# A change to a kernel

A Trainium2 kernel in raw Bass. Each change is traced through the code before it is run; then its result is given, and at the end why.

## The inputs

From the reference program:

~~~python
kernel_name = 'mk_adj_preln_d1_adj_256_b18c82'
_drawn_inputs = setup_inputs
def setup_inputs(seed: int = 0):
    np.random.seed(seed)
    _w = jnp.asarray
    def _rec_inputs():
        import jax
        import jax.numpy as jnp
        _gk = jax.random.key(seed)
        x = -0.000929 + 1 * jax.random.normal(jax.random.fold_in(_gk, 1), (8192, 256), jnp.float32)
        _w = (1.0 + jnp.arange(8192, dtype=jnp.float32)) ** -0.5
        _w = _w / _w.mean()
        _pij = jnp.clip(0.00195312 * _w[:, None] * _w[None, :], 0.0, 1.0)
        _a = jax.random.uniform(jax.random.fold_in(_gk, 2), (8192, 8192)) < _pij
        _a = jnp.logical_or(_a, jnp.eye(8192, dtype=bool))
        _af = _a.astype(jnp.float32)
        _af = _af * jax.random.uniform(jax.random.fold_in(_gk, 3), (8192, 8192), jnp.float32, 0.05, 1)
        adj = _af
        return x, adj
    x, adj = _rec_inputs()
    def _L0_gnn_setup():
        import jax, jax.numpy as jnp
        import numpy as np
        N = 4096
        IN = 256
        H = 8
        D = 32
        ALPHA = 0.2
        key = jax.random.key(seed)
        ks = jax.random.split(key, 9)
        xav = lambda k, sh: jax.random.normal(k, sh, jnp.float32) * np.float32(np.sqrt(2.0 / (sh[0] + sh[-1])))
        return {'x': jax.random.normal(ks[0], (N, IN), jnp.float32), 'adj_matrix': jax.random.uniform(ks[1], (N, N), jnp.float32), 'W': xav(ks[2], (H * D, IN)), 'We': xav(ks[3], (H, 1)), 'be': jnp.zeros((H,), jnp.float32), 'a_src': xav(ks[4], (H, D)), 'a_dst': xav(ks[5], (H, D)), 'Wr': xav(ks[6], (H * D, IN)), 'br': jnp.zeros((H * D,), jnp.float32)}
    _L0_gnn_all = _L0_gnn_setup()
    _L0_gnn_in = {k: v for k, v in _L0_gnn_all.items() if k in ('W', 'We', 'be', 'a_src', 'a_dst', 'Wr', 'br', )}
    del _L0_gnn_all
    return {
        "x": x,
        "adj": adj,
        "L0_gnn_W": _L0_gnn_in["W"],
        "L0_gnn_We": _L0_gnn_in["We"],
        "L0_gnn_be": _L0_gnn_in["be"],
        "L0_gnn_a_src": _L0_gnn_in["a_src"],
        "L0_gnn_a_dst": _L0_gnn_in["a_dst"],
        "L0_gnn_Wr": _L0_gnn_in["Wr"],
        "L0_gnn_br": _L0_gnn_in["br"],
    }
def setup_inputs(seed=0):
    import zlib
    import numpy as np
    out = dict(_drawn_inputs(seed))
    spreads = {'L0_gnn_be': (0.0, 2.0), 'L0_gnn_br': (0.0, 0.1)}
    factors = {'L0_gnn_We': 2.95, 'L0_gnn_a_src': 2.996}
    for name, (base, spread) in spreads.items():
        noise = np.random.default_rng([zlib.crc32(name.encode()), seed]).standard_normal(out[name].shape)
        drawn = base * np.exp(spread * noise) if base else spread * noise
        out[name] = jnp.asarray(drawn.astype(out[name].dtype))
    for name, factor in factors.items():
        out[name] = (out[name] * factor).astype(out[name].dtype)
    return out
~~~

## The kernel

This version passes the check below. Parts that the changes do not touch are left out, as marked.

~~~python
from contextlib import ExitStack
import numpy as np
import concourse.bass as bass
from concourse import mybir
ALU = mybir.AluOpType
ACT = mybir.ActivationFunctionType
F32 = mybir.dt.float32
U32 = mybir.dt.uint32
I32 = mybir.dt.int32
BF16 = mybir.dt.bfloat16
AX_X = mybir.AxisListType.X
P = 128
N = 8192
IN = 256
H = 8
D = 32
HD = H * D
TILES = N // P
UNITS = TILES // 2
ROW = HD + H
ALPHA = 0.2
EPS = 1e-5
NEG = -1e30
PAD = 8
JBITS = 17
LOW = (1 << JBITS) - 1
GSLOTS = 81
LANES = 4
PIECES = 8
PIECE = N // PIECES
FIRST = 1
HEAD = 9
GROUPS = ((4, (50, 32, 28, 24)),
          (8, (36, 26, 24, 22, 20, 18, 17, 15)),
          (16, (29, 20, 18, 16, 15, 14, 13, 11)),
          (24, (25, 17, 15, 14, 13, 12, 11, 9)),
          (32, (22, 15, 14, 13, 12, 11, 10, 8)),
          (40, (23, 15, 13, 12, 10, 9, 8, 7)),
          (48, (23, 13, 12, 11, 10, 9, 8, 7)),
          (56, (20, 13, 11, 10, 9, 8, 7, 6)))
# ... lines 41 to 47 stand in the diff
KMAX = 8 * (max(DIRECT) // 8 + 1)
VMAX = 8 * max(n for n, _ in SEGS.values())
WIDE = max(len(ks) * (HEAD + 2 * ks[0]) for _, ks in GROUPS)
RANKS = max(len(ks) * (ks[0] + 1) for _, ks in GROUPS)
OUTS = 4
LATE = 3
RES_FIRST = 13
GROUP = 8
HALF = N // 2
QUARTER = N // 4
STEPS = 4 * H
DST_BUFS = 3
TAIL = 51
SMALL_FROM = 50
SMALL = (GSLOTS * ROW - N // 2 - DST_BUFS * QUARTER - 4 * 512) // ROW
MASKED = -2.0 ** 100
# ... lines 64 to 69 stand in the diff
        self.segs, self.power = SEGS[max(a for a in SEGS if a <= t)]
        self.rounds = K // 8 + 1
# ... lines 72 to 78 stand in the diff
        n = self.K - self.act_slots
        cuts = [n * i // self.parts for i in range(self.parts + 1)]
        return list(zip(cuts[:-1], cuts[1:]))
    def slots(self, lo, hi):
        at, n = (self.ring + lo) % self.ring_slots, hi - lo
        first = min(n, self.ring_slots - at)
        return [(lo, at, first)] + ([(lo + first, 0, n - first)] if n > first else [])
    def slot(self, k):
        return self.slots(k, k + 1)[0][1]
class Group:
    def __init__(self, g, t0, ks):
        self.g, self.t0, self.ks, self.n, self.K = g, t0, ks, len(ks), ks[0]
        self.W, self.D = HEAD + 2 * ks[0], ks[0] + 1
        self.first = t0 - FIRST
        self.listed = t0 + self.n - FIRST
def plan():
    sources = [Source(FIRST + i, K, None, None) for i, K in enumerate(DIRECT)]
    units = [Unit(i, K, sources[i], None, None) for i, K in enumerate(DIRECT)]
    groups = []
    for g, (t0, ks) in enumerate(GROUPS):
        group = Group(g, t0, ks)
        groups.append(group)
        for i, K in enumerate(ks):
            sources.append(Source(t0 + i, group.K, group, i))
            units.append(Unit(len(units), K, None, group, i))
    found = [FOUND[u] if u < len(FOUND) else min(len(sources), u + LEAD) for u in range(len(units))]
    for group in groups:
        group.ranked_at = min(u for u in range(len(units)) if found[u] >= group.listed)
# ... lines 107 to 111 left out
    for un in units:
        if un.u == SMALL_FROM:
            at = 0
        un.ring = at
        un.free_at = [owner[un.slot(k)] for k in range(un.K)]
        un.parts_before, un.act_before = part_sums, acts
        for n, (lo, hi) in enumerate(un.dve_parts()):
            for k in range(lo, hi):
                owner[un.slot(k)] = ("part_sum", part_sums + n + 1)
        for k in range(un.K - un.act_slots, un.K):
            owner[un.slot(k)] = ("tile_sum", un.u + 1)
        part_sums += un.parts
        acts += un.act_slots
        at = (at + un.K) % un.ring_slots
        un.gather_seq = issued
        issued += un.K
        if un.u >= LATE:
            units[un.u - LATE].store_seq = issued
            issued += 1
        for group in groups:
            if group.dealt_after == un.u:
                group.deal_seq = issued
                issued += group.n
            if group.loaded_after == un.u:
                group.load_seq = issued
                issued += 1
    for un in units[-LATE:]:
        un.store_seq = issued
# ... lines 140 to 147 stand in the diff
def segments(n, power):
    bounds = [0]
    for s in range(1, n + 1):
        bounds.append(max(bounds[-1] + 8, int(round(N * (s / n) ** power))))
    return bounds
def gat_kernel(nc, x, adj, W, We, be, a_src, a_dst, Wr, br, out):
    table = nc.dram_tensor("table", (N + PAD, ROW), F32, kind="Internal").ap()
    resid = nc.dram_tensor("resid", (N, HD), F32, kind="Internal").ap()
    dst_rows = nc.dram_tensor("dst_rows", (H, N), F32, kind="Internal").ap()
    normed = nc.dram_tensor("normed", (UNITS, P, 2 * IN), F32, kind="Internal").ap()
    with ExitStack() as ctx:
        sources, units, groups, found, steps_taken = plan()
        lists = [nc.dram_tensor(f"lists{group.g}", (group.n * P, group.W), F32, kind="Internal").ap() for group in groups]
        def sb(name, shape, dt=F32):
            return ctx.enter_context(nc.sbuf_tensor(name, shape, dt))
        def sem(name):
            return ctx.enter_context(nc.semaphore(name))
        banks = ctx.enter_context(nc.psum_tensor("banks", [P, 8, 512], F32))
        ps_hnT = banks[:, 0:2, :].rearrange("p u (b n) -> p u b n", b=2)
        ps_hd = banks[:, 2:6, 0:ROW + H].rearrange("p (u b) n -> p u b n", u=2)
        ps_res = banks[:, 4:6, 0:HD]
        ps_dst = banks[:, 6, :]
        ps_w, ps_w2 = banks[:, 6, :], banks[:, 7, :]
        ps_sum = banks[:, 0:2, 0:HD]
        ps_pt = [banks[:, q, :] for q in (2, 3, 6, 7)]
# ... lines 173 to 179 stand in the diff
        eps = sb("eps", [P, 1])
        br_all = sb("br_all", [P, HD])
        be_all = sb("be_all", [P, H])
        we_all = sb("we_all", [P, H])
        seg_base = {(n, w): sb(f"seg_base{n}_{int(10 * w)}", [P, n * 8]) for n, w in sorted({(so.segs, so.power) for so in sources})}
        s_all = sb("s_all", [P, TILES, H])
        flags = sb("flags", [P, TILES])
        flagT = sb("flagT", [TILES, 1])
        flag_row = sb("flag_row", [1, TILES], I32)
        group_row = sb("group_row", [1, TILES // GROUP], I32)
        any_row = sb("any_row", [1, 1], I32)
        adj_sb = sb("adj_sb", [P, 2, N])
        arena = sb("arena", [P, max(GSLOTS * ROW + 4 * WIDE + 2 * IN, 3 * N)])
        gath = arena[:, 0:GSLOTS * ROW].rearrange("p (k r) -> p k r", r=ROW)
        stage, dealt = (arena[:, GSLOTS * ROW + i * 2 * WIDE:GSLOTS * ROW + (i + 1) * 2 * WIDE].rearrange(
            "p (b w) -> p b w", b=2) for i in range(2))
        work = sb("work", [P, max(5 * VMAX + 4 * KMAX, 2 * TILES * D)])
        val8, idx8, jpad, key_lo, key_hi = (work[:, i * VMAX:(i + 1) * VMAX] for i in range(5))
        idx8, jpad, key_lo, key_hi = (w.bitcast(U32) for w in (idx8, jpad, key_lo, key_hi))
        slot_lo, slot_hi = (work[:, 5 * VMAX + i * KMAX:5 * VMAX + (i + 1) * KMAX].bitcast(U32) for i in range(2))
        ahi = sb("ahi", [P, KMAX], U32)
        own = [sb(f"own{i}", [P, HEAD + 2 * K]) for i, K in enumerate(DIRECT)]
        ids = sb("ids", [P, TILES], U32)
        left = [5 * VMAX + 2 * KMAX]
        def spare(width):
            left[0] += width
# ... lines 206 to 227 left out
        def sums_of(u):
            return out_sb[u % OUTS if u < TAIL or u % OUTS < 2 else 2 + u % OUTS]
# ... lines 230 to 258 left out
        h_sb = [work[:, 0:TILES * D], work[:, TILES * D:2 * TILES * D]]
        ot_sb = hx_two[0:D, 0:2, 0:P]
        umax = sb("umax", [P, 2])
        ushift = sb("ushift", [P, 2])
        uleak = sb("uleak", [P, 2])
        nmax = sb("nmax", [P, 2])
        uden2 = sb("uden2", [P, 2, 2])
        uden = sb("uden", [P, 2])
        urec = sb("urec", [P, 2])
        dres = prob[:, 0, 0:HD]
        dout = prob[:, 0, HD:2 * HD]
        at[0] = SMALL * ROW
        first_bias = part(N // 2).bitcast(BF16)
        first_dst = [part(QUARTER) for _ in range(DST_BUFS)]
        first_pt = [part(512) for _ in range(4)]
        assert at[0] <= GSLOTS * ROW
        first_a = adj_sb[:, 1, :]
        first_u = [arena[:, 0:N] if h in (ASIDE_HEAD, ASIDE_HEAD + 2) else adj_sb[:, 0, :] for h in range(H)]
        assert SMALL * ROW >= N
        def own_on_vector(h, r):
            return r % 2 == 1 or h >= ASIDE_HEAD
        def turned_before(h):
            if h == ASIDE_HEAD:
                return None
            return h - 2 if h > ASIDE_HEAD else h - 1
        first_res, first_out = prob[:, 0, 20 * H:20 * H + HD], prob[:, 1, 20 * H:20 * H + HD]
        first_max, first_top, first_leak, first_nmax, first_den, first_rec = (
# ... lines 286 to 292 stand in the diff
            "proj_done", "hd_copied", "s_done", "normed_out0", "normed_out1", "normed_out2", "normed_out3", "hx_in0", "hx_in1", "hx_in2", "res_ps", "res_done",
            "hd_out0", "hd_out1", "res_out0", "res_out1", "res_out2", "dst_ps", "dst_turned", "dst_out", "pad_set", "pad_out", "base_set",
            "lower_set", "consts_set",
            "adj_in00", "adj_in01", "adj_in10", "adj_in11", "maxed", "scanned", "jshift", "masked_keys", "keyed", "sorted_",
            "dec", "decoded", "pre_done", "flag_a", "flag_b",
            "headed", "validated", "counted", "compared", "above_summed", "rank_ps", "rank_picked", "rank_added", "ranked",
            "over_a", "over_b", "over_c",
            "landed0", "landed1", "landed2", "landed3", "z1", "z2", "z3", "z_ready", "exped", "summed_p", "recip",
            "weighted", "part_sum", "tile_sum", "evac",
            "fl_t", "fl_max", "fl_row", "fl_ready", "gr_ready", "act_weighted", "flag_init",
            "d_adj", "d_free", "d_mask", "d_ot", "d_oT", "d_dst0", "d_dst1", "d_w", "d_h0", "d_h1", "d_acc", "d_u1", "d_m1", "d_m2", "d_m", "d_leak", "d_own", "d_src", "d_exp",
            "d_tr", "d_ev", "d_used", "d_pv", "d_sum", "d_rec", "d_fin", "d_res", "d_out")}
        def hold(eng, semaphore, value):
            eng.wait_ge(semaphore, value)
            eng.sem_inc(S["held"], 1)
        def flagged_tiles(eng, body):
            eng.wait_ge(S["any_ready"], 1)
            flagged = eng.value_load(any_row[0:1, 0:1], min_val=0, max_val=1)
            with eng.If(flagged > 0):
                with eng.Fori(0, TILES // GROUP) as gr:
                    some = eng.value_load(group_row[0:1, bass.ds(gr, 1)], min_val=0, max_val=1)
                    with eng.If(some > 0):
                        with eng.Fori(0, GROUP) as r:
                            t = gr * GROUP + r
                            flag = eng.value_load(flag_row[0:1, bass.ds(t, 1)], min_val=0, max_val=1)
                            with eng.If(flag > 0):
                                body(eng, t)
# ... lines 320 to 345 left out
        def _(sp):
# ... lines 347 to 361 left out
            def load_piece(c, n):
                    so, b = sources[c], c % 2
                    cols = slice(n * PIECE, (n + 1) * PIECE)
# ... lines 365 to 369 left out
                    sp.dma_start(adj_sb[:, b, cols], load_adj(so.t)[:, cols]).then_inc(lane, 16)
# ... lines 371 to 386 left out
            sp.dma_start(first_a, load_adj(0)).then_inc(S["t_adj"], 16)
            sp.wait_ge(S["tile_sum"], SMALL_FROM)
            sp.dma_start(first_res, resid[0:P, :]).then_inc(S["t_res"], 16)
            for i in range(STEPS):
                h, r = divmod(i, 4)
                if i >= DST_BUFS:
                    sp.wait_ge(S["t_u"], i - DST_BUFS + 1)
                sp.dma_start(first_dst[i % DST_BUFS], dst_rows[h:h + 1, r * QUARTER:(r + 1) * QUARTER].partition_broadcast(P)[:, 0, :]
                             ).then_inc(S[f"t_dst{i % DST_BUFS}"], 16)
# ... lines 396 to 419 left out
        def _(pool):
# ... lines 421 to 491 left out
            def store(un):
                pool.wait_ge(S["evac"], un.u + 1)
# ... lines 494 to 499 left out
                pool.indirect_dma_start(
                    out[:, :], bass.IndirectOffsetOnAxis(ap=record(un)[:, 0:1].bitcast(U32), axis=0),
                    sums_of(un.u), None,
                    bounds_check=N - 1, oob_is_err=False, compute_op=ALU.add).then_inc(lane, 16)
            def deal(group):
                pool.wait_ge(S["ranked"], group.g + 1)
                for i in range(group.n):
                    lane = turn(group.deal_seq + i)
                    pool.indirect_dma_start(
                        lists[group.g][:, :], bass.IndirectOffsetOnAxis(ap=rank[:, group.g % 2, i:i + 1], axis=0),
                        stage[:, group.g % 2, i * group.W:(i + 1) * group.W], None,
                        bounds_check=group.n * P - 1, oob_is_err=False).then_inc(lane, 16)
            def load_dealt(group):
                landed(pool, group.deal_seq + group.n)
                if group.g == 0:
                    pool.wait_ge(S["dst_out"], 64)
                if group.g >= 2:
                    before = groups[group.g - 2]
                    landed(pool, units[before.first + before.n - 1].store_seq + 1)
                    pool.wait_ge(S["pre_done"], before.first + before.n)
                lane = turn(group.load_seq)
                pool.dma_start(dealt[:, group.g % 2, 0:group.n * group.W].rearrange("p (n w) -> p n w", n=group.n),
                               lists[group.g].rearrange("(n p) w -> p n w", p=P)).then_inc(lane, 16)
            for un in units:
                gather(un)
                if un.u >= LATE:
                    store(units[un.u - LATE])
                for group in groups:
                    if group.dealt_after == un.u:
                        deal(group)
                    if group.loaded_after == un.u:
                        load_dealt(group)
# ... lines 532 to 537 stand in the diff
            v = nc.vector
            for c in range(2):
                dve.wait_ge(S["wt_done"], c + 1)
                v.tensor_copy(w_all[:, c, 0:HD], ps_w[:, 0:HD])
                v.tensor_copy(w_all[:, c, 272:528], ps_w[:, HD:2 * HD])
                v.tensor_copy(w_all[:, c, HD:HD + 16], ps_w2[:, 0:16]).then_inc(S["wt_copied"], 1)
            dve.sem_inc(S["x_free"], 4)
            dve.wait_ge(S["small_in"], 48)
            def normalize(u, q):
                i = u // 4 if isinstance(u, int) else u >> 2
                dve.wait_ge(S[f"x_in{q}"], 16 * i + 16)
                for b in range(2):
                    last = v.bn_stats(stat[:, q, b, :], x_sb[:, q, b, :])
                last.then_inc(S["bn_done"], 1)
                hold(dve, S["bn_done"], u + 1)
                for b in range(2):
                    last = v.bn_aggr(mv[:, q, b, :], stat[:, q, b, :])
                last.then_inc(S["mv_done"], 1)
                dve.wait_ge(S["sd_done"], u + 1)
                v.reciprocal(rstd[:, q, :], sdev[:, q, :]).then_inc(S["rstd_done"], 1)
                dve.wait_ge(S["rstd_done"], u + 1)
                if not isinstance(u, int) or u >= 2:
                    dve.wait_ge(S["hnT_ps"], u - 1)
                for b in range(2):
                    last = v.tensor_scalar(hn[:, q % 2, b, :], x_sb[:, q, b, :], mv[:, q, b, 0:1],
                                           rstd[:, q, b:b + 1], ALU.subtract, ALU.mult)
                last.then_inc(S["hn_done"], 1)
            def add_biases(u, q):
                dve.wait_ge(S["hd_copied"], u + 1)
                v.tensor_copy(sd_all[:, bass.ts(u, 2), :], hd_sb[:, q % 2, :, HD:ROW])
                v.tensor_tensor(s_all[:, bass.ts(u, 2), :], hd_sb[:, q % 2, :, ROW:ROW + H],
                                be_all[:, :].unsqueeze(1).to_broadcast([P, 2, H]), ALU.add).then_inc(S["s_done"], 1)
# ... lines 570 to 586 left out
            def keys(c):
# ... lines 588 to 592 left out
                v.scalar_tensor_tensor(out=jpad[:, 0:VN], in0=idx8[:, 0:VN], scalar=float(1 << JBITS),
                                       in1=seg_base[so.segs, so.power][:, :], op0=ALU.mult, op1=ALU.add
# ... lines 595 to 666 left out
            def count(group):
# ... lines 668 to 680 left out
                v.tensor_reduce(degree[:, 0:n], va, AX_X, ALU.add).then_inc(S["counted"], 1)
# ... lines 682 to 685 left out
                v.tensor_reduce(above_sum[:, 0:D], above[:, 0:n * D].rearrange("p (n d) -> p d n", n=n), AX_X, ALU.add
                                ).then_inc(S["above_summed"], 1)
            def place(group):
# ... lines 689 to 695 left out
                v.tensor_reduce(rank_f[:, 0:n], av, AX_X, ALU.add).then_inc(S["rank_added"], 1)
# ... lines 697 to 704 left out
            def softmax_step(un, m):
# ... lines 706 to 709 left out
                if m == 0:
                    landed(dve, un.gather_seq + K)
                    dve.wait_ge(S["pre_done"], u + 1)
                    for k, at, n in un.slots(0, K):
                        last = v.tensor_tensor(zv[:, k:k + n, :], zv[:, k:k + n, :], gath[:, at:at + n, HD:ROW], ALU.add)
# ... lines 715 to 726 left out
                elif m == 5:
                    dve.wait_ge(S["exped"], u + 1)
                    v.tensor_reduce(rsum[:, :], prh, AX_X, ALU.add).then_inc(S["summed_p"], 1)
                elif m == 6:
                    dve.wait_ge(S["summed_p"], u + 1)
                    v.reciprocal(rinv[:, b, :], rsum[:, :]).then_inc(S["recip"], 1)
            def weight(un):
                dve.wait_ge(S["exped"], un.u + 1)
                for lo, hi in un.dve_parts():
                    for k, at, n in un.slots(lo, hi):
                        gv = gath[:, at:at + n, 0:HD].rearrange("p k (h d) -> p k h d", d=D)
                        pb = prob[:, un.u % 2, k * H:(k + n) * H].rearrange("p (k h) -> p k h", h=H)
                        last = v.tensor_tensor(gv, gv, pb.unsqueeze(3).to_broadcast([P, n, H, D]), ALU.mult)
                    last.then_inc(S["weighted"], 1)
            def evacuate(un):
                u = un.u
                dve.wait_ge(S["tile_sum"], u + 1)
                dve.wait_ge(S["recip"], u + 1)
                if u >= OUTS:
                    landed(dve, units[u - OUTS].store_seq + 1)
                v.tensor_tensor(sums_of(u).rearrange("p (h d) -> p h d", d=D),
                                ps_sum[:, u % 2, :].rearrange("p (h d) -> p h d", d=D),
                                rinv[:, u % 2, :].unsqueeze(2).to_broadcast([P, H, D]), ALU.mult).then_inc(S["evac"], 1)
            def first_scores(i):
                h, r = divmod(i, 4)
                b, cols = h % 2, slice(r * QUARTER, (r + 1) * QUARTER)
                u, w = first_u[h][:, cols], first_dst[i % DST_BUFS]
                if i == 0:
                    dve.wait_ge(S["t_adj"], 16)
# ... lines 756 to 763 stand in the diff
                    if before is None:
                        dve.wait_ge(S["tile_sum"], len(units))
                    elif before >= 0:
                        dve.wait_ge(S["t_tr"], before * 16 + 4 * r + 4)
                    v.tensor_scalar(u, first_a[:, cols], we_all[:, h:h + 1], s_all[:, 0, h:h + 1], ALU.mult, ALU.add
                                    ).then_inc(S["t_own_v"], 1)
# ... lines 770 to 776 stand in the diff
                    v.tensor_reduce(first_top[:, b:b + 1], first_max, AX_X, ALU.max).then_inc(S["t_m1"], 1)
                    dve.wait_ge(S["t_m1"], h + 1)
                    v.scalar_tensor_tensor(out=first_leak[:, b:b + 1], in0=first_top[:, b:b + 1], scalar=ALPHA,
                                           in1=first_top[:, b:b + 1], op0=ALU.mult, op1=ALU.max).then_inc(S["t_m2"], 1)
                    dve.wait_ge(S["t_m2"], h + 1)
                    v.tensor_scalar(first_nmax[:, b:b + 1], first_leak[:, b:b + 1], -1.0, None, ALU.mult
                                    ).then_inc(S["t_m"], 1)
                v.scalar_tensor_tensor(out=u, in0=u, scalar=ALPHA, in1=u, op0=ALU.mult, op1=ALU.max
                                       ).then_inc(S["t_leak"], 1)
            def first_finish(h):
                b = h % 2
                dve.wait_ge(S["t_exp"], 4 * h + 4)
                v.tensor_reduce(first_den[:, b:b + 1], first_sum[:, b, :], AX_X, ALU.add).then_inc(S["t_sum"], 1)
                dve.wait_ge(S["t_sum"], h + 1)
                v.reciprocal(first_rec[:, b:b + 1], first_den[:, b:b + 1]).then_inc(S["t_rec"], 1)
                if h == 0:
                    dve.wait_ge(S["t_res"], 16)
                dve.wait_ge(S["t_rec"], h + 1)
                dve.wait_ge(S["t_oT"], h + 1)
                v.scalar_tensor_tensor(out=first_out[:, h * D:(h + 1) * D], in0=ps_out[:, b, :],
                                       scalar=first_rec[:, b:b + 1], in1=first_res[:, h * D:(h + 1) * D],
                                       op0=ALU.mult, op1=ALU.add).then_inc(S["t_fin"], 1)
            def first_step(i):
                if i < STEPS:
                    first_scores(i)
                if i % 4 == 1 and i >= 9:
                    first_finish(i // 4 - 2)
            def flag_columns():
                dve.wait_ge(S["fl_t"], 1)
                v.tensor_reduce(flagT[:, :], ps_flag[0:TILES, 0:P], AX_X, ALU.max).then_inc(S["fl_max"], 1)
            def flag_rows():
                dve.wait_ge(S["fl_row"], 1)
                v.tensor_scalar(flag_row[:, :], ps_flag_row[0:1, 0:TILES], 0.0, None, ALU.is_gt).then_inc(S["fl_ready"], 1)
                dve.wait_ge(S["fl_ready"], 1)
                v.tensor_reduce(group_row[:, :], flag_row[:, :].rearrange("p (g r) -> p g r", r=GROUP), AX_X, ALU.max
                                ).then_inc(S["gr_ready"], 1)
                dve.wait_ge(S["gr_ready"], 1)
                v.tensor_reduce(any_row[:, :], group_row[:, :], AX_X, ALU.max).then_inc(S["any_ready"], 1)
            done_finds = 1
            for un in units[:TAIL]:
# ... lines 817 to 825 left out
                c = done_finds if done_finds < found[un.u] else None
                steps = 0 if c is None else 2 * sources[c].rounds
                if c is not None:
                    find(c)
                for m in range(max(steps, 4)):
                    if m < steps:
                        sort_step(c, m)
                    if m < 4:
                        softmax_step(un, m)
                if c is not None:
                    decode(c)
                    done_finds += 1
                if un.u:
                    evacuate(units[un.u - 1])
                for group in groups:
                    if group.placed_at == un.u:
                        place(group)
                for m in range(4, 7):
                    softmax_step(un, m)
                weight(un)
                for group in groups:
                    if group.ranked_at == un.u and not group.at_once:
                        count(group)
            for un in units[TAIL:]:
                for m in range(4):
                    softmax_step(un, m)
# ... lines 852 to 861 stand in the diff
                for m in range(4, 7):
                    softmax_step(un, m)
                weight(un)
# ... lines 865 to 870 stand in the diff
            def dense_tile(dve, t):
                    n = dve.snap(done)
                    dve.wait_ge(S["d_adj"], n * 16 + 16)
                    v.tensor_scalar(bias_m, a_t, 0.0, NEG, ALU.is_le, ALU.mult).then_inc(S["d_mask"], 1)
                    hold(dve, S["d_mask"], n + 1)
                    def scores(g, h, b):
                        u = [u_sb[b][:, r * HALF:(r + 1) * HALF] for r in range(2)]
                        def leak(r):
                            v.scalar_tensor_tensor(out=u[r], in0=u[r], scalar=ALPHA, in1=u[r],
                                                   op0=ALU.mult, op1=ALU.max).then_inc(S["d_leak"], 1)
                        hold(dve, S["d_pv"], g + 1)
                        v.tensor_scalar(u[0], a_t[:, 0:HALF], we_all[:, bass.ds(h, 1)],
                                        s_all[:, bass.ds(t, 1), bass.ds(h, 1)].rearrange("p a h -> p (a h)"),
                                        ALU.mult, ALU.add).then_inc(S["d_own"], 1)
                        for r in range(2):
                            dve.wait_ge(S[f"d_dst{r}"], n * (16 * H) + (h * 16 + 16))
                            w = dst_bc[:, r * HALF:(r + 1) * HALF]
                            v.tensor_tensor(w, w, bias_m[:, r * HALF:(r + 1) * HALF], ALU.add).then_inc(S["d_w"], 1)
                        for r in range(2):
                            hold(dve, S["d_src"] if r else S["d_own"], g + 1)
                            hold(dve, S["d_w"], g * 2 + (r + 1))
                            v.tensor_tensor_reduce(u[r], u[r], dst_bc[:, r * HALF:(r + 1) * HALF], 1.0, -3e38,
                                                   ALU.add, ALU.max, umax[:, r:r + 1]).then_inc(S["d_u1"], 1)
                        dve.wait_ge(S["d_u1"], g * 2 + 3)
                        leak(0)
                        dve.wait_ge(S["d_u1"], g * 2 + 4)
# ... lines 897 to 905 left out
                    def finish(g, h, b):
                        dve.wait_ge(S["d_exp"], g * 2 + 2)
                        v.tensor_tensor(uden[:, b:b + 1], uden2[:, b, 0:1], uden2[:, b, 1:2], ALU.add
# ... lines 909 to 913 left out
                        v.scalar_tensor_tensor(out=dout[:, bass.ts(h, D)], in0=ps_out[:, b, :],
                                               scalar=urec[:, b:b + 1], in1=dres[:, bass.ts(h, D)],
                                               op0=ALU.mult, op1=ALU.add).then_inc(S["d_fin"], 1)
# ... lines 917 to 931 left out
        def _(act):
# ... lines 933 to 981 left out
            def exps(un):
                u, K, b = un.u, un.K, un.u % 2
                act.wait_ge(S["z_ready"], u + 1)
                if u >= 2:
                    act.wait_ge(S["act_weighted"], units[u - 1].act_before)
                s.activation(prob[:, b, 0:K * H], pre[:, b, 0:K * H], ACT.Exp).then_inc(S["exped"], 1)
                act.wait_ge(S["exped"], u + 1)
                for k in range(K - un.act_slots, K):
# ... lines 990 to 1020 left out
            def first_exp(h, r):
                act.wait_ge(S["t_leak"], 4 * h + r + 1)
                act.wait_ge(S["t_m"], h + 1)
                u = first_u[h][:, r * QUARTER:(r + 1) * QUARTER]
# ... lines 1025 to 1032 left out
            def first_step(i):
                h, r = divmod(i, 4)
                if h:
                    if r == 0:
                        first_exp(h - 1, 0)
                    if r < 3:
                        first_exp(h - 1, r + 1)
                    if r == 0 and h >= 2:
                        first_sums_out(h - 2)
                    for q in range(4 * r, 4 * r + 4):
                        seen = (h - 1) * 16 + q + 1
                        act.wait_ge(S["t_tr"], seen)
                        if seen > 4:
                            act.wait_ge(S["t_used"], seen - 4)
                        s.activation(first_pt[q % 4], ps_pt[q % 4], ACT.Copy).then_inc(S["t_ev"], 1)
                if h < H and r == (1 if h else 3):
                    if h == 0:
                        landed(act, units[TAIL - 1].store_seq + 1)
                        act.wait_ge(S["over_c"], len(groups))
                        act.wait_ge(S["flag_b"], TILES - FIRST)
                        for b in range(2):
                            act.wait_ge(S[f"hd_out{b}"], 16 * (UNITS // 2))
                    if h >= 2:
                        act.wait_ge(S["t_used"], (h - 1) * 16)
                    act.dma_start(h_sb[h % 2][:, :].rearrange("p (c d) -> p c d", d=D),
                                  table[PAD:PAD + N, h * D:(h + 1) * D].rearrange("(c p) d -> p c d", p=P)
                                  ).then_inc(S[f"t_h{h % 2}"], 16)
                if h < H and not own_on_vector(h, r):
                    if i == 0:
                        act.wait_ge(S["t_adj"], 16)
                        act.wait_ge(S["scanned"], segs_before[-1] + sources[-1].segs)
                    cols = slice(r * QUARTER, (r + 1) * QUARTER)
                    s.activation(first_u[h][:, cols], first_a[:, cols], ACT.Identity, scale=we_all[:, h:h + 1],
                                 bias=s_all[:, 0, h:h + 1]).then_inc(S["t_own"], 1)
            prepare(units[0])
            for un in units:
                late = un.u + 1 < len(units) and (un.steps or units[un.u + 1].place == 0)
                if un.u + 1 < len(units) and not late:
                    prepare(units[un.u + 1])
                for i in un.steps:
                    first_step(i)
                exps(un)
                if late:
                    prepare(units[un.u + 1])
                if un.u and RES_FIRST + un.u - 1 < TILES:
                    residual(RES_FIRST + un.u - 1)
            for i in range(steps_taken, STEPS + 4):
                first_step(i)
# ... lines 1081 to 1133 left out
        def _(pe):
# ... lines 1135 to 1186 left out
            def tile_sums(un):
                u, K = un.u, un.K
                if u >= 2:
                    pe.wait_ge(S["evac"], u - 1)
# ... lines 1191 to 1196 left out
                if not un.act_slots:
# ... lines 1198 to 1200 left out
                for n in range(un.act_slots):
                    k = K - un.act_slots + n
# ... lines 1203 to 1226 left out
            def first_step(i):
                h, r = i // 4 - 1, i % 4
                if h < 0:
                    return
                hv = h_sb[h % 2][:, :].rearrange("p (c d) -> p c d", d=D)
                def turn_back(g):
                    pe.wait_ge(S["t_ot"], g + 1)
                    m.transpose(ps_out[:, g % 2, :], ot_sb[:, g % 2, :], ident[0:D, 0:D]).then_inc(S["t_oT"], 1)
                def weighted(q):
                    if q == 0:
                        pe.wait_ge(S[f"t_h{h % 2}"], 16 * (h // 2 + 1))
                    pe.wait_ge(S["t_ev"], h * 16 + q + 1)
                    for j in range(4):
                        last = m.matmul(ps_acc[:, h % 2, :], hv[:, 4 * q + j, :], first_pt[q % 4][:, j * P:(j + 1) * P],
                                        start=(q == 0 and j == 0), stop=(q == 15 and j == 3))
                    last.then_inc(S["t_used"], 1)
                pe.wait_ge(S["t_exp"], 4 * h + r + 1)
                for q in range(4 * r, 4 * r + 4):
                    for j in range(4):
                        last = m.transpose(ps_pt[q % 4][:, j * P:(j + 1) * P],
                                           first_u[h][:, (4 * q + j) * P:(4 * q + j + 1) * P], ident[:, :])
                    last.then_inc(S["t_tr"], 1)
                    if q == 1 and h:
                        turn_back(h - 1)
                    if q >= 2:
                        weighted(q - 2)
                if r == 3:
                    weighted(14)
                    weighted(15)
                    if h == H - 1:
                        turn_back(h)
            for un in units:
                for group in groups:
                    if group.at_once and group.ranked_at == un.u:
                        ranks(group)
                ahead = units[un.u + 1].steps if un.u >= TAIL and un.u + 1 < len(units) else []
                if un.u == TAIL:
                    for i in un.steps:
                        first_step(i)
                for i in ahead:
                    first_step(i)
                tile_sums(un)
                if RES_FIRST + un.u < TILES:
                    residual(RES_FIRST + un.u)
# ... lines 1271 to 1286 stand in the diff
            pe.reg_mov(done, 0)
            def dense_tile(pe, t):
                    n = pe.snap(done)
                    def turn_back(g, b):
                        hold(pe, S["d_ot"], g + 1)
                        m.transpose(ps_out[:, b, :], ot_sb[:, b, :], ident[0:D, 0:D]).then_inc(S["d_oT"], 1)
                    def head(h, b, landed, first=False):
                        g = n * H + h
                        pe.wait_ge(S[f"d_h{b}"], n * (16 * H // 2) + landed)
                        hv = h_sb[b][:, :].rearrange("p (c d) -> p c d", d=D)
                        def weighted(q):
                            pe.wait_ge(S["d_ev"], g * 16 + (q + 1))
                            for r in range(4):
                                last = m.matmul(ps_acc[:, b, :], hv[:, 4 * q + r, :],
                                                pt_sb[q % 4][:, r * P:(r + 1) * P], start=(q == 0 and r == 0),
                                                stop=(q == 15 and r == 3))
                            return last.then_inc(S["d_used"], 1)
                        for q in range(16):
                            if q % 8 == 0:
                                pe.wait_ge(S["d_exp"], g * 2 + (q // 8 + 1))
                            for r in range(4):
                                last = m.transpose(ps_pt[q % 4][:, r * P:(r + 1) * P],
                                                   u_sb[b][:, (4 * q + r) * P:(4 * q + r + 1) * P], ident[:, :])
                            last.then_inc(S["d_tr"], 1)
                            if q == 1 and not first:
                                turn_back(g - 1, 1 - b)
                            if q >= 2:
# ... lines 1314 to 1347 left out
~~~

## The check

Each version is built for the chip and then run in the instruction-level simulator with its race detector on. The run must end, and the outputs must be finite and agree with the reference within bounds. A version can fail by a data race, a semaphore race, a deadlock, NaN or inf, wrong values, a read of memory that it has not written, or a refusal by the build. The simulator fills memory that was never written with NaN and refuses most reads of bytes that still belong to an earlier tile.

## Change 1, to the kernel above

~~~diff
--- before.py
+++ after.py
@@ -41,7 +41,7 @@
 DIRECT = (75, 61, 58)
 SEGS = {1: (35, 2.3), 2: (26, 2.0), 3: (19, 2.0), 4: (17, 1.9), 8: (14, 2.1), 14: (12, 1.8), 16: (9, 2.0), 24: (9, 2.1), 32: (7, 2.0),
         48: (7, 1.6)}
-FOUND = (5, 7, 10, 12, 15, 16, 18, 20, 21, 22)
+FOUND = (5, 8, 11, 14, 16, 17, 18, 20, 21, 22)
 LEAD = 13
 GMAX = max(len(ks) for _, ks in GROUPS)
 KLIST = max(ks[0] for _, ks in GROUPS)
@@ -64,6 +64,7 @@
 PACE = 9.0
 ASIDE_HEAD = 5
 HOOKED = 6
+MASKED_ASIDE = 22
 class Source:
     def __init__(self, t, K, group, place):
         self.t, self.K, self.group, self.place = t, K, group, place
@@ -72,7 +73,7 @@
 class Unit:
     def __init__(self, u, K, source, group, place):
         self.u, self.K, self.source, self.group, self.place = u, K, source, group, place
-        self.act_slots = 0 if u >= TAIL else K // 2 if K < 18 else 10 if K < 20 or K > 38 else 14 if K < 32 else 16
+        self.act_slots = K // 3 if u >= TAIL else K // 2 if K < 18 else 10 if K < 20 or K > 38 else 14 if K < 32 else 16
         self.ring_slots = SMALL if u >= SMALL_FROM else GSLOTS
         self.parts = 2 if K < 30 else 3 if K < 40 else 8
     def dve_parts(self):
@@ -140,8 +141,8 @@
         issued += 1
     passed, taken = 0.0, 0
     for un in units:
-        passed += 1.35 * (un.K + 1) if un.u >= TAIL else 0.0
-        un.steps = range(taken, min(STEPS, int(passed / PACE)))
+        passed += (1.35 * (un.K + 1) if un.u >= TAIL else 0.0) + (2 * PACE if un.u == TAIL else 0.0)
+        un.steps = range(taken, min(4 * ASIDE_HEAD, int(passed / PACE)))
         taken = max(taken, un.steps.stop)
     assert taken <= 4 * ASIDE_HEAD
     return sources, units, groups, found, taken
@@ -173,7 +174,7 @@
         ps_acc = banks[0:D, 4:6, 0:P]
         ps_out = banks[:, 4:6, 256:256 + D]
         ps_rank, ps_above = banks[:, 2, :], banks[:, 3, :]
-        ps_flag, ps_flag_row = banks[:, 4, 384:512], banks[:, 5, 384:512]
+        ps_flag, ps_flag_row = banks[:, 0, :], banks[:, 1, :]
         ident = sb("ident", [P, P])
         ones = sb("ones", [P, P])
         w_all = sb("w_all", [P, 2, 528])
@@ -286,7 +287,7 @@
             own[0][:, lo:hi] for lo, hi in ((0, 4), (4, 6), (6, 8), (8, 10), (10, 12), (12, 14)))
         first_sum = own[0][:, 16:24].rearrange("p (b r) -> p b r", b=2)
         S = {n: sem(n) for n in (
-            "t_adj", "t_res", "t_dst0", "t_dst1", "t_dst2", "t_h0", "t_h1", "t_bias", "t_own", "t_own_v", "t_w", "t_u", "t_leak", "t_m1", "t_m2", "t_m",
+            "t_adj", "t_res", "t_dst0", "t_dst1", "t_dst2", "t_h0", "t_h1", "t_bias", "t_masked", "t_own", "t_own_v", "t_w", "t_u", "t_leak", "t_m1", "t_m2", "t_m",
             "t_exp", "t_tr", "t_ev", "t_used", "t_ot", "t_oT", "t_sum", "t_rec", "t_fin", "t_out", "any_ready",
             "ones_set", "held", "ident_set", "blk_zero", "blk_in", "w_in", "small_in", "wt_done", "wt_copied",
             "x_in0", "x_in1", "x_in2", "x_in3", "x_free", "bn_done", "mv_done", "sd_done", "eps_set", "rstd_done", "hn_done", "hnT_ps", "hnT_done",
@@ -532,6 +533,12 @@
             for un in units[-LATE:]:
                 store(un)
             landed(pool, units[-1].store_seq + 1)
+            pool.wait_ge(S["t_bias"], 1)
+            for i in range(MASKED_ASIDE, STEPS):
+                r, w = i % 4, first_dst[i % DST_BUFS]
+                pool.wait_ge(S[f"t_dst{i % DST_BUFS}"], 16 * (i // DST_BUFS + 1))
+                nc.gpsimd.tensor_tensor(w, w, first_bias[:, r * QUARTER:(r + 1) * QUARTER], ALU.add
+                                        ).then_inc(S["t_masked"], 1)
             pool.sem_inc(S["d_free"], 1)
         @block.vector
         def _(dve):
@@ -756,8 +763,10 @@
                     dve.wait_ge(S["tile_sum"], SMALL_FROM)
                     v.tensor_scalar(first_bias, first_a, 0.0, MASKED, ALU.is_le, ALU.mult).then_inc(S["t_bias"], 1)
                     dve.wait_ge(S["t_bias"], 1)
-                dve.wait_ge(S[f"t_dst{i % DST_BUFS}"], 16 * (i // DST_BUFS + 1))
-                v.tensor_tensor(w, w, first_bias[:, cols], ALU.add).then_inc(S["t_w"], 1)
+                if i < MASKED_ASIDE:
+                    dve.wait_ge(S[f"t_dst{i % DST_BUFS}"], 16 * (i // DST_BUFS + 1))
+                if i < MASKED_ASIDE:
+                    v.tensor_tensor(w, w, first_bias[:, cols], ALU.add).then_inc(S["t_w"], 1)
                 own_done = [j for j in range(i + 1) if own_on_vector(*divmod(j, 4)) == own_on_vector(h, r)]
                 if own_on_vector(h, r):
                     before = turned_before(h)
@@ -770,7 +779,10 @@
                     dve.wait_ge(S["t_own_v"], len(own_done))
                 else:
                     dve.wait_ge(S["t_own"], len(own_done))
-                dve.wait_ge(S["t_w"], i + 1)
+                if i < MASKED_ASIDE:
+                    dve.wait_ge(S["t_w"], i + 1)
+                else:
+                    dve.wait_ge(S["t_masked"], i + 1 - MASKED_ASIDE)
                 v.tensor_tensor_reduce(u, u, w, 1.0, -3e38, ALU.add, ALU.max, first_max[:, r:r + 1]).then_inc(S["t_u"], 1)
                 dve.wait_ge(S["t_u"], i + 1)
                 if r == 3:
@@ -852,10 +864,6 @@
                 for group in groups:
                     if group.placed_at == un.u:
                         place(group)
-                if un.u == TAIL + 1:
-                    flag_columns()
-                if un.u == TAIL + 2:
-                    flag_rows()
                 for i in un.steps:
                     first_step(i)
                 evacuate(units[un.u - 1])
@@ -865,6 +873,10 @@
             evacuate(units[-1])
             for i in range(steps_taken, STEPS + 4):
                 first_step(i)
+                if i == 27:
+                    flag_columns()
+                if i == 30:
+                    flag_rows()
             first_finish(H - 1)
             done = dve.alloc_register("dense_dve")
             dve.reg_mov(done, 0)
@@ -1271,16 +1283,17 @@
                 for group in groups:
                     if group.ranked_at == un.u and not group.at_once:
                         ranks(group)
-                if un.u == TAIL:
+            for i in range(steps_taken, STEPS + 4):
+                first_step(i)
+                if i == 26:
+                    pe.wait_ge(S["evac"], len(units))
                     pe.wait_ge(S["over_c"], len(groups))
                     pe.wait_ge(S["flag_b"], TILES - FIRST)
                     m.transpose(ps_flag[0:TILES, 0:P], flags[:, :], ident[:, :]).then_inc(S["fl_t"], 1)
-                if un.u == TAIL + 1:
+                if i == 28:
                     pe.wait_ge(S["fl_max"], 1)
                     m.matmul(ps_flag_row[0:1, 0:TILES], flagT[:, :], ident[0:TILES, 0:TILES], start=True, stop=True
                              ).then_inc(S["fl_row"], 1)
-            for i in range(steps_taken, STEPS + 4):
-                first_step(i)
             pe.sem_inc(S["d_pv"], 2)
             pe.sem_inc(S["d_used"], 4)
             done = pe.alloc_register("dense_pe")
~~~

### Trace

1. The diff, in order.
   - `FOUND`: entries 1 to 5 change to 8, 11, 14, 16, 17.
   - `MASKED_ASIDE = 22` is new.
   - `act_slots` is `K // 3` for `u >= TAIL`, where it was 0.
   - `plan()`: a bonus of `2 * PACE` at `TAIL`, and a cap of `4 * ASIDE_HEAD` = 20.
   - `ps_flag` and `ps_flag_row` move from banks 4 and 5 to banks 0 and 1.
   - A semaphore `t_masked` is added.
   - Pool adds the bias into `first_dst` for steps 22..31.
   - The vector engine skips that add, and waits on `t_masked` instead of `t_w`.
   - `flag_columns` and `flag_rows` move to after steps 27 and 30. Their PE parts move to after steps 26 and 28, with a new wait on `evac`.

2. `FOUND`. Does any group's `ranked_at` move? Group 0 has `listed` = 7: found[1] was 7 and is 8, so u=1 both times. Group 1 has 15: found[4] was 15 and is 16, so u=4 both times. Group 2 has 23: u=10 both times. Source 7 (group 1, stage 1) is now found in unit 1, and source 15 (group 2, stage 0) in unit 4. Stage 0 was dealt for group 0, whose ranking belongs to unit 1. The waits in `decode` and the multiple-find loop (lines 817 to 825) are left out, so the printed code shows only that the parities stay apart and the ranking units stand.

3. Steps by unit. There are 63 units, and units 51..62 have K = 10, 9, 8, 7, 20, 13, 11, 10, 9, 8, 7, 6. `passed` at 51 is 14.85 + 18 = 32.85, so steps 0..2. Next come 46.35 (3, 4), 58.5 (5), 69.3 (6), 97.65 (7..9), 116.55 (10, 11), 132.75 (12, 13), 147.6 (14, 15), 161.1 (16), 173.25 (17, 18), 184.05 (19) and 193.5 (none, capped at 20). `taken` = 20, so the assertion holds. The lists for 51..61 are nonempty, so `late` is unchanged there.

4. Can step 20 fall inside the unit loop, where `before is None` waits for `tile_sum` 63? The cap keeps steps 20 and up in the closing loop, after `evacuate(units[-1])`. Closed.

5. Can the earlier steps deadlock? PE at u=51 runs steps 0..2, then ahead steps 3 and 4, before `tile_sums(51)`. Step 4 waits for `t_exp` 1. That needs `t_m` 1 from vector step 3 in unit 52, which comes before `evacuate(units[51])`. The vector's softmax of unit 52 needs its gather: `SMALL` = 9096 // 264 = 34, unit 50 takes slots 0..10, unit 51 11..20, unit 52 21..29. None of 52's slots belongs to 51.
   Weighted(0) needs the `t_h0` load of ACT step 3, which waits for store 50. Pool issues that after gather 53 (slots 30..33, 0..3, the latter owned by unit 50, already summed) and after `evac` 51, which the vector gives in unit 51. No cycle.

6. A middle trip: PE at u=54 runs 7, 8, 9 before `tile_sums(54)`. Gather 55 takes 11..30, owned by 51, 52 and 53, all summed. Gather 56 takes 31..33 and 0..9, owned by 53 and 54; PE at 55 has summed 54. Gather 57 takes 10..20, of 54 and 55, and is needed when PE is at 56. Late ones: 60 takes 6..13 (56, 57), 61 14..20 (57), 62 21..26 (58). Each needs sums at least two units back.

7. `act_slots` in the tail: 3, 3, 2, 2, 6, 4, 3, 3, 3, 2, 2, 2. `plan()` counts them in `act_before` and gives the slots to `tile_sum`. ACT starts after its `exped` wait; `z_ready` lies behind the vector's `landed`. Reuse of `prob` is held by `act_weighted` at `units[u - 1].act_before`, which covers u-2. `first_res` and `first_out` begin at column 160, and K=20 ends at 160. PE's nonzero branch is partly left out. ACT reaches `exps(51)` before unit 52's steps, so PE's wait there does not close a ring.

8. Do banks 2 to 5 clash with earlier users now that step 4 runs sooner? `ps_rank` in bank 2 is last used for group 7, ranked at u=50. PE's first transpose into bank 2 follows `t_m` 1, after vector unit 52's place point. Bank 4 gets weighted(0) after `t_ev` 1, an ACT step of unit 52. ACT's last residual, tile 63, sits in unit 51 ahead of it, on a queue that the Trainium skill's PSUM page calls strict FIFO. Bank 4's first sum follows it.

9. Flags in banks 0 and 1. Other users are `ps_sum`. PE waits for `evac` 63 before the transpose, so every vector read there is finished. `ps_pt` uses 2, 3, 6, 7 and `ps_acc`/`ps_out` 4, 5, so no same-bank traffic remains.
   Order: PE step 26 needs `t_exp` 23, hence vector steps 22 and 23. ACT step 26 asks the vector for nothing later. The vector waits for `fl_t` after 27. PE step 28 needs `t_m` 7, given in vector step 27, before `flag_columns`; then `fl_max` is available. Vector step 29 finishes head 5 with `t_oT` 6, given inside PE step 28. `flag_rows` after 30 finds `fl_row`. The closing loops reach 35, so all four hooks run.

10. Pool's adds. i=22 uses slot 1 and waits for `t_dst1` >= 128; slot 1's loads are 1, 4, ..., 22, the eighth, 16·8 = 128. i=31 is slot 1 again, eleventh, 176. Load i waits for `t_u` i-2, so step i-3 has read the slot. The next load of the slot waits for `t_u` i+1, after the vector read that itself waited for `t_masked` i-21. So neither the bytes nor the semaphore has two unordered users. At i=31 the vector wants 10 and Pool gives 10.

11. Are the operands legal, and can Pool arrive? Both are SBUF, fp32 plus bf16, on Pool, which per the Trainium skill's GPSIMD page does elementwise adds and cannot access PSUM. `first_bias` is written once and awaited through `t_bias`. Pool first waits for the stores, which need `evac` 63; the vector issues that before step 20, so step 22's wait is met. Gathers stay below column 34·264 = 8976, clear of `first_dst`, and head 5's `first_u` ends at 8192.

12. Leftovers: `t_w` now ends at 22, and its printed waits stop at 22. One more semaphore stays under the 256 on the core, of which some are reserved. `d_free` follows the adds in Pool's stream, and every add is consumed by the vector.

13. Weighing: no printed line yields a cycle, an unordered access or a wrong value. The riskiest new access is Pool's in-place write to `first_dst`, closed by `dve.wait_ge(S["t_masked"], i + 1 - MASKED_ASIDE)` with SP's `t_u` wait. The remaining doubt is in left-out lines around the finds and PE's handling of ACT slots. The forecast is a pass.

Verdict before the run: it passes the check (chance of passing: 80 in 100).

### Result

The version passed the check.

## Why change 1 passed

A near version failed with a data race:

~~~text
PsumBankConflict: PSUM bank conflict (core 0): DVE READ(banks) and the earlier PE WRITE(banks) both use PSUM bank 1, partitions 0-31, and nothing orders them: the earlier instruction is PE instruction #1666 and engine DVE is only synchronized with PE instructions through #1665.
Prior Instruction I-25187 :  PE Matmult wait:S[flag_b]>=63 out=[dt.float32@banks_set+896:[[4096, 64], [1, 128]]] in=[dt.float32@ident_set:[[128, 128], [1, 128]], dt.float32@flags_set:[[64, 128], [1, 64]]] start_tensor_calc=True stop_tensor_calc=True is_transpose=True tile_size=(128, 64) tile_position=(0, 0)  update:S[fl_t]++1
[cut]
~~~

From that version to this one:

~~~diff
--- before.py
+++ after.py
@@ -175,5 +175,5 @@
         ps_out = banks[:, 4:6, 256:256 + D]
         ps_rank, ps_above = banks[:, 2, :], banks[:, 3, :]
-        ps_flag, ps_flag_row = banks[:, TAIL % 2, 384:512], banks[:, 1 - TAIL % 2, 384:512]
+        ps_flag, ps_flag_row = banks[:, 0, :], banks[:, 1, :]
         ident = sb("ident", [P, P])
         ones = sb("ones", [P, P])
@@ -868,8 +868,4 @@
                     first_step(i)
                 evacuate(units[un.u - 1])
-                if un.u == TAIL + 1:
-                    flag_columns()
-                if un.u == TAIL + 2:
-                    flag_rows()
                 for m in range(4, 7):
                     softmax_step(un, m)
@@ -878,4 +874,8 @@
             for i in range(steps_taken, STEPS + 4):
                 first_step(i)
+                if i == 27:
+                    flag_columns()
+                if i == 30:
+                    flag_rows()
             first_finish(H - 1)
             done = dve.alloc_register("dense_dve")
@@ -1284,14 +1284,15 @@
                     if group.ranked_at == un.u and not group.at_once:
                         ranks(group)
-                if un.u == TAIL:
+            for i in range(steps_taken, STEPS + 4):
+                first_step(i)
+                if i == 26:
+                    pe.wait_ge(S["evac"], len(units))
                     pe.wait_ge(S["over_c"], len(groups))
                     pe.wait_ge(S["flag_b"], TILES - FIRST)
                     m.transpose(ps_flag[0:TILES, 0:P], flags[:, :], ident[:, :]).then_inc(S["fl_t"], 1)
-                if un.u == TAIL + 1:
+                if i == 28:
                     pe.wait_ge(S["fl_max"], 1)
                     m.matmul(ps_flag_row[0:1, 0:TILES], flagT[:, :], ident[0:TILES, 0:TILES], start=True, stop=True
                              ).then_inc(S["fl_row"], 1)
-            for i in range(steps_taken, STEPS + 4):
-                first_step(i)
             pe.sem_inc(S["d_pv"], 2)
             pe.sem_inc(S["d_used"], 4)
~~~

The easiest place to break is the flag transpose sharing banks 0 and 1 with `ps_sum`. The near version issued it under `if un.u == TAIL:`, right behind `tile_sums(un)` for unit 51, into `banks[:, TAIL % 2, 384:512]`. TAIL is 51, so that is bank 1, and the message's offset 896 is 512 + 384. Unit 51's sums lie in `ps_sum[:, u % 2, :]`, bank 1 too. Of PE's semaphores, `evacuate` waits only for `tile_sum`, which covers PE up to the sums. The message says the same: DVE is synchronized through #1665 and the transpose is #1666. The DVE read is likely that evacuation; the message does not name it. Disjoint columns do not help, since the rule, in the message and on the Trainium skill's PSUM page, goes by bank and quadrant.

This version sends the transpose after PE step 26, behind `pe.wait_ge(S["evac"], len(units))`. All 63 evacuations have then completed. Later vector reads there are the flag ones, behind `fl_t` and `fl_row`. The last transposes and accumulations use banks 2 to 7.

The hooks do not close a ring. PE step 28 needs `t_m` 7, given in vector step 27 before `flag_columns()`, and vector step 29 needs `t_oT` 6, given inside PE step 28.

Pool's new adds are held by `t_dst`, `t_bias` and `t_masked`.

The trace in hindsight. The forecast was right. Step 9 decided it, with the wait on `evac` 63 and the order of steps 26 to 30. One phrase there is false: "Other users are `ps_sum`". `ps_hnT` also names banks 0 and 1; it serves the earlier projection, so the conclusion stands. The recounts hold: SMALL 34, 20 steps taken, `t_dst1` 128 at step 22 and 176 at step 31, `t_masked` 10 at step 31. Steps 2 and 7 rested partly on left-out lines (the multiple finds, PE's branch for ACT slots). The pass settles both for the simulator, along with the absence of a deadlock in steps 5 and 6. A run on the chip: not run.

To carry over. When a small PE result is moved into a PSUM bank and quadrant that another engine evacuates, check that PE's write and each evacuation there are ordered, one way round or the other: a semaphore on the earlier sums does not order the later write, and separate columns do not separate a bank.
